# A change to a kernel

A Trainium2 kernel in raw Bass. Each change is traced through the code before it is run; then its result is given, and at the end why.

## The inputs

From the reference program:

~~~python
kernel_name = 'mk_sandwich_d1_jaxref_r4_7f2b18'
~~~

The reference program's inputs, by name, type and shape:

~~~text
L0_attn_x: float32 [16, 1024, 256]
L0_attn_w_qkv: float32 [256, 768]
L0_attn_w_proj: float32 [256, 256]
L0_ffn_W_base: float32 [256, 256]
L0_ffn_b_base: float32 [256]
L0_ffn_Wd1: float32 [8, 256, 64]
L0_ffn_bd1: float32 [8, 64]
L0_ffn_Wd2: float32 [8, 64, 256]
L0_ffn_bd2: float32 [8, 256]
L0_ffn_Wa_down: float32 [8, 256, 64]
L0_ffn_ba_down: float32 [8, 64]
L0_ffn_Wa_up: float32 [8, 64, 256]
L0_ffn_ba_up: float32 [8, 256]
~~~

## The kernel

This version passes the check below. Parts that the changes do not touch are left out, as marked.

~~~python
from contextlib import ExitStack
import concourse.bass as bass
from concourse import mybir
F32 = mybir.dt.float32
F16 = mybir.dt.float16
U32 = mybir.dt.uint32
ALU = mybir.AluOpType
ACT = mybir.ActivationFunctionType
AX = mybir.AxisListType
class Signal:
    def __init__(self, sem, per_batch, unit=1):
        self.sem, self.per_batch, self.unit = sem, per_batch, unit
    def at(self, batch, events):
        return (batch * self.per_batch + events) * self.unit
def first(batch):
    return isinstance(batch, int) and batch == 0
def sandwich_kernel(nc, x, w_qkv, w_proj, W_base, b_base, Wd1, bd1, Wd2, bd2, Wa_down, ba_down, Wa_up, ba_up, out):
    B, N, C = x.shape
    P = 128
    T = N // P
    KC = C // P
    HEADS, M = 16, 64
    D = C // HEADS
    PAIRS = HEADS // 2
    GROUP = N // M
# ... lines 26 to 28 left out
    HALF = N // 2
# ... lines 30 to 38 left out
    with ctx:
        def sb(name, shape, dt=F32):
            return ctx.enter_context(nc.sbuf_tensor(name, shape, dt))
        def sig(name, per_batch, unit=1):
            return Signal(ctx.enter_context(nc.semaphore(name)), per_batch, unit)
        identf = sb("identf", [P, P])
        ident = sb("ident", [P, P], F16)
        onesf = sb("onesf", [P, HD2])
        sel32 = sb("sel32", [P, HD2])
        ones16 = sb("ones16", [P, P], F16)
        pool16 = sb("pool16", [P, P // GROUP], F16)
# ... lines 50 to 62 left out
        wqkv = sb("wqkv", [P, 2, KC, 3 * C], F16)
        wd1 = sb("wd1", [P, 2, KC, EH], F16)
        bd1_2 = sb("bd1_2", [2, EH], F16)
        wbase = sb("wbase", [P, 2, KC, C], F16)
        wdown = sb("wdown", [P, NE, 2, KC, HID], F16)
        bdownT = sb("bdownT", [HID, NE])
        wup = sb("wup", [HID + 1, NE, C])
        wproj = sb("wproj", [P, KC, C])
        R2 = sb("R2", [P, EP, GR])
        m2b2T = sb("m2b2T", [P, KC, NE])
        b2sq = sb("b2sq", [1, NE])
        xin = sb("xin", [P, T, C])
        xin16 = xin[:, :, :].bitcast(F16)
        xtmp = sb("xtmp", [P, T // 2, C])
        xres = sb("xres", [P, T, C])
        yout = sb("yout", [P, T, C])
        stats = sb("stats", [P, 4, T, 6])
        mv = sb("mv", [P, 4, T, 2])
# ... lines 81 to 87 stand in the diff
        QS = sb("QS", [P, PAIRS, N], F16)
        KS = sb("KS", [P, PAIRS, N], F16)
        ao = QS[:, :, :].rearrange("p a n -> p (a n)").bitcast(F32)[:, 0:T * C].rearrange("p (t c) -> p t c", t=T)
        KlB = sb("KlB", [P, PAIRS, P], F16)
        QlB = sb("QlB", [P, PAIRS, P], F16)
        KlC = sb("KlC", [P, PAIRS, M], F16)
        LB = sb("LB", [P, 2, 2, 2, P], F16)
        LC = sb("LC", [P, 2, 2, M], F16)
        V = sb("V", [P, T, PAIRS, HD2])
        E = sb("E", [P, ESLOTS, HALF])
        mx3 = sb("mx3", [P, PAIRS, 2])
        nm3 = sb("nm3", [P, 2, PAIRS])
        F3 = sb("F3", [P, PAIRS, 2], F16)
        F3T = sb("F3T", [2 * PAIRS, P], F16)
        mx1 = sb("mx1", [P, T, HEADS])
        nm1 = sb("nm1", [P, T, PAIRS, 2])
        F1 = sb("F1", [P, T, PAIRS, 4], F16)
# ... lines 105 to 121 left out
        x16 = sb("x16", [P, 2, T, C + 2], F16)
        x2T = sb("x2T", [P, 2, KC, N], F16)
        H = sb("H", [P, 2, T, EH], F16)
# ... lines 125 to 132 left out
        dsel = sb("dsel", [P, 2, KC, HID], F16)
        usel = sb("usel", [HID + 1, C])
        bsel = sb("bsel", [HID, 1])
        hid = sb("hid", [HID + 1, N])
        ringA = [ctx.enter_context(nc.psum_tensor(f"ringA{i}", [P, 512], F32)) for i in range(3)]
        ringF = [ctx.enter_context(nc.psum_tensor(f"ringF{i}", [P, 512], F32)) for i in range(2)]
        NS = [ctx.enter_context(nc.psum_tensor(f"NS{i}", [P, 512], F32)) for i in range(2)]
        KV = ctx.enter_context(nc.psum_tensor("KV", [P, 512], F32))
        USES_A = ([("pk", k) for k in range(4)] + [("kl", 0), ("ql", 0)] + [("pv", k) for k in range(4)]
                  + [("lk", k) for k in range(3)] + [("lq", k) for k in range(2)] + [("pk", k) for k in (4, 5)]
                  + [("m3", k) for k in range(4)] + [("pk", 6), ("m3", 4), ("pk", 7)]
                  + [("m3", k) for k in range(5, 16)] + [("f3", 0)])
        for k in range(16):
# ... lines 146 to 154 stand in the diff
        USES_F += [("pad", 0)] * (len(USES_F) % 2)
        USES_A += [("pad", 0)] * (-len(USES_A) % 3)
        kinds = {}
        for kind, k in USES_A + USES_F + [("sv", 3), ("ss", 3)]:
            kinds[kind] = max(kinds.get(kind, 0), k + 1)
        full = {kind: sig("full_" + kind, n) for kind, n in kinds.items()}
        freed = {kind: sig("freed_" + kind, n) for kind, n in kinds.items()}
        def bank(kind, k):
            if (kind, k) in USES_A:
                return ringA[USES_A.index((kind, k)) % 3]
            if kind == "sv":
                return (NS[0], NS[1], NS[0], KV)[k]
            if kind == "ss" and k != 1:
                return (KV, None, KV, NS[1])[k]
            return ringF[USES_F.index((kind, k)) % 2]
        def last_reader(b, kind, k):
            uses, n = (USES_A, 3) if (kind, k) in USES_A else (USES_F, 2)
            at = uses.index((kind, k))
            if kind in AHEAD:
# ... lines 174 to 177 left out
            while uses[at - n][0] == "pad" or last and uses[at - n][0] in AHEAD:
                at -= n
            kind, k = uses[at - n]
            return freed[kind], b + 1 if kind in AHEAD else b, k + 1
        s_load = sig("weights_loaded", 1, 16)
        s_const = sig("constants_copied", 1, 16)
        s_set = sig("setup_step", 1)
        s_setp = sig("setup_step_pool", 1)
        s_fold = sig("fold_rows_made", 1)
        s_amax = sig("magnitudes", 1)
        s_setpe = sig("setup_step_pe", 1)
        s_apart = ctx.enter_context(nc.semaphore("apart"))
        x_in = sig("x_loaded", 1, 16)
        x_res = sig("x_residual_loaded", 1, 16)
        y_out = sig("y_stored", 1, 16)
        st_done = [sig(f"stats{i}", 2 * T) for i in range(4)]
        rs_done = [sig(f"rstd{i}", 4) for i in range(4)]
# ... lines 195 to 200 stand in the diff
        l_hi = sig("landmark_hi", 2)
        s2_full = sig("s2_full", 1)
        k2 = sig("k2", 5)
        k2e = sig("k2e", 1)
        k2b = sig("k2b", 2)
        k2t_full = sig("k2t_full", 2)
        k2t_blk = sig("k2t_blk", 2)
        ct_full = sig("ct_full", 1)
        cb_full = sig("cb_full", 1)
        dm = sig("dm", 4)
        a0_full = sig("a0_full", 1)
        a0_done = sig("a0_done", 1)
        m3_step = sig("m3_step", 4)
# ... lines 214 to 254 left out
        assert o <= ESLOTS * HALF
# ... lines 256 to 258 left out
        b1hi = small[0:2, EH:2 * EH].bitcast(F16)[:, 0:EH]
# ... lines 260 to 278 left out
        def _(sp):
            load = lambda dst, src: sp.dma_start(dst, src).then_inc(s_load.sem, 16)
            sp.dma_start(xin[:, :, :], x[0, :, :].rearrange("(t p) c -> p t c", p=P)).then_inc(x_in.sem, 16)
            load(f_qkv, chan(w_qkv))
            load(f_base, chan(W_base))
            for k in range(KC):
                load(f_d1[:, k, :].rearrange("p (e h) -> p e h", e=NE), Wd1[:, k * P:(k + 1) * P, :].rearrange("e p h -> p e h"))
                load(f_dn[:, k, :].rearrange("p (e h) -> p e h", e=NE), Wa_down[:, k * P:(k + 1) * P, :].rearrange("e p h -> p e h"))
            load(wproj[:, :, :], chan(w_proj))
            for r in range(2):
                load(f_b1[r:r + 1, :], bd1.rearrange("(a e) h -> a (e h)", a=1))
            load(f_w2, Wd2.rearrange("(q e) h c -> (e h) q c", e=2))
            load(f_b2, bd2)
            load(f_bd, ba_down)
# ... lines 293 to 298 stand in the diff
            sp.dma_start(KS[96:96 + 2 * PAIRS, :, :], KS[0:2 * PAIRS, :, :]).then_inc(s_const.sem, 16)
            sp.wait_ge(s_set.sem, DVE_SETUP)
            tok = lambda t: t.rearrange("(t p) c -> p t c", p=P)
            def residual(b):
                if not first(b):
                    sp.wait_ge(y_done.sem, y_done.at(b - 1, 2))
                    sp.sem_inc(s_apart, 1)
                sp.dma_start(xres[:, :, :], tok(x[b, :, :])).then_inc(x_res.sem, 16)
            def store(b):
# ... lines 308 to 316 stand in the diff
                    if j == 2:
                        if not first(b):
                            sp.wait_ge(x1_done.sem, x1_done.at(b - 1, 2))
                            sp.sem_inc(s_apart, 1)
                    sp.wait_ge(freed["pk"].sem, freed["pk"].at(b, 2 * j + 2))
                    sp.sem_inc(s_apart, 1)
                    S = KS if j < 2 else QS
                    for q in range(4):
                        for a, part in enumerate((0, 1, 0)):
                            sp.dma_start(S[32 * a:32 * a + 32, 4 * (j % 2) + q, :],
                                         stage[32 * q:32 * q + 32, j % 2, part, :]).then_inc(stk[j].sem, 16)
                sp.wait_ge(freed["f3"].sem, freed["f3"].at(b, 1))
                sp.sem_inc(s_apart, 1)
                sp.dma_start(QlB[96:96 + 2 * PAIRS, :, :], F3T[:, :].unsqueeze(1).to_broadcast([2 * PAIRS, PAIRS, P]))\
                    .then_inc(fold3.sem, 16)
# ... lines 332 to 337 stand in the diff
            body(0, True)
            body(1, True)
            with sp.Fori(2, B - 1) as b:
                body(b, True)
            body(B - 1, False)
            store(B - 1)
            sp.wait_ge(y_out.sem, y_out.at(B - 1, 1))
        @block.gpsimd
        def _(pool):
            made = [0]
            def step(ins):
                made[0] += 1
                ins.then_inc(s_setp.sem, 1)
# ... lines 351 to 353 left out
            step(pool.memset(pool16[:, :], 1.0 / GROUP))
            step(affine(pool, pool16[:, :], ALU.is_ge, 0.0, 0, [[-GROUP, P // GROUP]], 1))
            step(affine(pool, pool16[:, :], ALU.is_ge, 0.0, GROUP - 1, [[GROUP, P // GROUP]], -1))
# ... lines 357 to 369 left out
            def inverse_std(b, i, eps):
                pool.wait_ge(st_done[i].sem, st_done[i].at(b, 2 * T))
                pool.sem_inc(s_apart, 1)
                pool.tensor_scalar(vtmp[:, i, :], mv[:, i, :, 1], eps[:, 0:1], None, ALU.add).then_inc(rs_done[i].sem, 1)
                pool.wait_ge(rs_done[i].sem, rs_done[i].at(b, 1))
                pool.sem_inc(s_apart, 1)
                pool.tensor_tensor(rstd[:, i, :], vtmp[:, i, :], neg_half[:, :].to_broadcast([P, T]), ALU.pow).then_inc(rs_done[i].sem, 1)
                pool.wait_ge(rs_done[i].sem, rs_done[i].at(b, 2))
                pool.sem_inc(s_apart, 1)
                pool.tensor_tensor(vtmp[:, i, :], mv[:, i, :, 0], rstd[:, i, :], ALU.mult).then_inc(rs_done[i].sem, 1)
                pool.wait_ge(rs_done[i].sem, rs_done[i].at(b, 3))
                pool.sem_inc(s_apart, 1)
                pool.tensor_scalar(nmr[:, i, :], vtmp[:, i, :], -1.0, None, ALU.mult).then_inc(rs_done[i].sem, 1)
                pool.wait_ge(rs_done[i].sem, rs_done[i].at(b, 4))
                pool.sem_inc(s_apart, 1)
# ... lines 385 to 387 left out
            def norm1(b):
                inverse_std(b, 0, eps_ln)
                for g in range(2):
                    if g:
                        pool.wait_ge(xhi.sem, xhi.at(b, 1))
                        pool.sem_inc(s_apart, 1)
                        pool.wait_ge(xlo.sem, xlo.at(b, 1))
                        pool.sem_inc(s_apart, 1)
                    else:
                        if not first(b):
                            pool.wait_ge(xhi.sem, xhi.at(b - 1, 2))
                            pool.sem_inc(s_apart, 1)
# ... lines 400 to 402 left out
                    pool.wait_ge(xhi.sem, xhi.at(b, g + 1))
                    pool.sem_inc(s_apart, 1)
                    pool.tensor_tensor(xin16[:, g * G:(g + 1) * G, C:2 * C], xtmp[:, :, :],
                                       xin16[:, g * G:(g + 1) * G, 0:C], ALU.subtract).then_inc(xlo.sem, 1)
            def kernel2_blocks(b):
                if not first(b):
                    pool.wait_ge(x2lo.sem, x2lo.at(b - 1, 2))
                    pool.sem_inc(s_apart, 1)
                pool.wait_ge(k2.sem, k2.at(b, 5))
                pool.sem_inc(s_apart, 1)
# ... lines 413 to 415 left out
                pool.sem_inc(s_apart, 1)
# ... lines 417 to 419 left out
                pool.sem_inc(s_apart, 1)
# ... lines 421 to 425 left out
            def norm2(b):
                inverse_std(b, 2, eps_ln)
                if not first(b):
                    pool.wait_ge(y_out.sem, y_out.at(b - 1, 1))
                    pool.sem_inc(s_apart, 1)
                for t in range(T):
                    affine_norm(yout[:, t, :], xres[:, t, :], 2, t).then_inc(xn2.sem, 1)
                for g in range(2):
                    pool.wait_ge(x2hi.sem, x2hi.at(b, g + 1))
                    pool.sem_inc(s_apart, 1)
                    pool.tensor_tensor(x16[:, 1, g * G:(g + 1) * G, 0:C], yout[:, g * G:(g + 1) * G, :],
                                       x16[:, 0, g * G:(g + 1) * G, 0:C], ALU.subtract).then_inc(x2lo.sem, 1)
            def ffn_residual(b):
# ... lines 439 to 441 left out
                for g in range(2):
                    pool.wait_ge(yn.sem, yn.at(b, (g + 1) * G))
                    pool.sem_inc(s_apart, 1)
                    pool.tensor_tensor(yout[:, g * G:(g + 1) * G, :], yout[:, g * G:(g + 1) * G, :],
                                       xres[:, g * G:(g + 1) * G, :], ALU.add).then_inc(y_done.sem, 1)
            def body(b, more):
                if not first(b):
                    norm2(b - 1)
                kernel2_blocks(b)
                if more:
                    norm1(b + 1)
                if not first(b):
# ... lines 454 to 480 left out
            body(B - 1, False)
            norm2(B - 1)
            ffn_residual(B - 1)
        @block.scalar
        def _(act):
            A = nc.scalar.activation
            act.wait_ge(s_setp.sem, POOL_FOLD)
            A(KS[0:2 * PAIRS, :, :], fsel.unsqueeze(2).to_broadcast([2 * PAIRS, PAIRS, N]), ACT.Copy).then_inc(s_fold.sem, 1)
            def take(b, kind, k):
                act.wait_ge(full[kind].sem, full[kind].at(b, k + 1))
                return bank(kind, k)
            def halves1(b, groups):
# ... lines 493 to 506 stand in the diff
                        act.wait_ge(stk[j - 2].sem, stk[j - 2].at(b, 12))
                    for h in range(2):
                        k = 2 * j + h
                        A(stage[:, j % 2, 0, h * HALF:(h + 1) * HALF], take(b, "pk", k)[:, :], ACT.Copy)\
                            .then_inc(pk_hi.sem, 1)
            def landmarks(b):
                for n, kind in enumerate(("kl", "ql")):
                    ps = take(b, kind, 0)[:, 0:2 * M].rearrange("p (g m) -> p g m", g=2)
                    if n == 0:
                        A(LC[:, 0, :, :], ps, ACT.Copy)
                    for h in range(2):
                        ins = A(LB[:, n, 0, :, h * M:(h + 1) * M], ps, ACT.Identity, scale=head_mask[:, h:h + 1])
                    ins.then_inc(l_hi.sem, 1)
            def landmark_stack(b):
                for k in range(2):
                    A(KlB[0:96, :, :].rearrange("p (g q) n -> p q g n", g=2)[:, 2 * k:2 * k + 2, :, :],
                      take(b, "lk", k)[0:96, :].rearrange("p (q g n) -> p q g n", q=2, g=2), ACT.Copy).then_inc(freed["lk"].sem, 1)
                A(KlC[0:96, :, :].rearrange("p (g q) m -> p q g m", g=2),
                  take(b, "lk", 2)[0:96, :].rearrange("p (q g m) -> p q g m", q=4, g=2), ACT.Copy).then_inc(freed["lk"].sem, 1)
                for k in range(2):
                    A(QlB[0:96, :, :].rearrange("p (g q) n -> p q g n", g=2)[:, 2 * k:2 * k + 2, :, :],
                      take(b, "lq", k)[0:96, :].rearrange("p (q g n) -> p q g n", q=2, g=2), ACT.Copy).then_inc(freed["lq"].sem, 1)
            def values(b):
                for k in range(4):
                    A(V[:, 2 * k:2 * k + 2, :, :], take(b, "pv", k)[:, :].rearrange("p (t a d) -> p t a d", t=2, a=PAIRS),
                      ACT.Copy).then_inc(freed["pv"].sem, 1)
            def kernel2_exp(b):
                act.wait_ge(k2.sem, k2.at(b, 2))
                A(K2c[:, :, :], K2c[:, :, :], ACT.Exp, scale=score_scale[:, 0:1]).then_inc(k2e.sem, 1)
            def kernel2_transposed(b):
                for q in range(2):
                    act.wait_ge(k2t_full.sem, k2t_full.at(b, q + 1))
                    A(Bblk[:, 4 * q:4 * q + 4, :], NS[1 - q][:, :].rearrange("p (a n) -> p a n", a=4), ACT.Copy)\
                        .then_inc(k2t_blk.sem, 1)
            def fold_rows3(b):
                A(F3T[:, :], take(b, "f3", 0)[0:2 * PAIRS, :].bitcast(F16)[:, 0:P], ACT.Copy).then_inc(freed["f3"].sem, 1)
            def fold_rows1(b):
                A(F1T, take(b, "f1", 0)[0:4 * PAIRS, :].bitcast(F16), ACT.Copy).then_inc(freed["f1"].sem, 1)
            def exp3(b, k):
                ps = take(b, "s3", k)
                if k >= ESLOTS:
                    act.wait_ge(kv_full.sem, kv_full.at(b, k - ESLOTS + 1))
                A(E[:, k % ESLOTS, :], ps[:, :], ACT.Exp, scale=score_scale[:, 0:1]).then_inc(freed["s3"].sem, 1)
            def exp1(b, k):
                ps = take(b, "s1", k)
                if k == 0:
                    act.wait_ge(kv_full.sem, kv_full.at(b, 2 * T))
                if k >= ESLOTS:
                    act.wait_ge(full["sv"].sem, full["sv"].at(b, (k - ESLOTS) // GP + 1))
                A(E[:, k % ESLOTS, :], ps[:, :], ACT.Exp, scale=score_scale[:, 0:1]).then_inc(freed["s1"].sem, 1)
            def ns_blocks(b, k):
                act.wait_ge((a0_done if k == 0 else ns_x).sem, (a0_done if k == 0 else ns_x).at(b, 1 if k == 0 else 2 * k))
                A(Ablk[0:M, :, 0:M], X[0:M, :, 0:M], ACT.Copy)
                A(Ablk[M:P, :, M:P], X[M:P, :, 0:M], ACT.Copy).then_inc(ns_a.sem, 1)
            def ns_copy(b, k):
                for q in range(2):
                    act.wait_ge(ns_b.sem, ns_b.at(b, 2 * k + q + 1))
                    A(T1[:, 4 * q:4 * q + 4, :], NS[q][:, 0:4 * XA].rearrange("p (a n) -> p a n", a=4), ACT.Copy)\
                        .then_inc(ns_t.sem, 1)
            def attn_out(b, ks):
                for k in ks:
                    A(ao[:, 2 * k:2 * k + 2, :], take(b, "pr", k)[:, :].rearrange("p (t c) -> p t c", t=2), ACT.Copy)\
                        .then_inc(freed["pr"].sem, 1)
            def halves2(b, groups):
                if not first(b):
                    act.wait_ge(full["gr"].sem, full["gr"].at(b - 1, EP))
                for g in groups:
                    act.wait_ge(xn2.sem, xn2.at(b, 4 * g + 4))
                    A(x16[:, 0, 4 * g:4 * g + 4, 0:C], yout[:, 4 * g:4 * g + 4, :], ACT.Copy).then_inc(x2hi.sem, 1)
            def transposed2(b):
                for part, kind in ((0, "x2h"), (1, "x2l")):
                    for k in range(4):
                        A(x2T[:, part, k // 2, (k % 2) * HALF:(k % 2 + 1) * HALF], take(b, kind, k)[:, :], ACT.Copy)\
                            .then_inc(freed[kind].sem, 1)
                A(xsum[:, :], take(b, "xs", 0)[:, 0:KC], ACT.Copy).then_inc(freed["xs"].sem, 1)
            def hidden(b, t):
                A(H[:, 0, t, :], take(b, "h", t)[:, :], ACT.Relu).then_inc(h_hi.sem, 1)
            def adapter(b):
                for k in range(2):
                    if k == 0:
                        act.wait_ge(sel.sem, sel.at(b, 3))
                    A(hid[0:HID, k * HALF:(k + 1) * HALF], take(b, "dn", k)[0:HID, :], ACT.Relu,
                      scale=scale_w[0:HID, 3:4], bias=bsel[:, 0:1]).then_inc(freed["dn"].sem, 1)
            def ffn_out(b, k):
                A(yout[:, 2 * k:2 * k + 2, :], take(b, "ff", k)[:, :].rearrange("p (t c) -> p t c", t=2), ACT.Copy)\
                    .then_inc(freed["ff"].sem, 1)
            def body(b, more):
                ffn = not first(b)
# ... lines 595 to 620 left out
                for k in range(5):
                    ns_copy(b, k)
                    if ffn and k == 4:
                        adapter(b - 1)
                    if 1 <= k < 4:
                        exp1(b, 2 * k - 2)
                        exp1(b, 2 * k - 1)
                    ns_blocks(b, k + 1)
                    if k == 3:
                        exp1(b, 6)
                        exp1(b, 7)
                    if more and k < 2:
                        halves1(b + 1, (k,))
                if ffn:
                    for k in range(4):
# ... lines 636 to 650 stand in the diff
                body(b, True)
            body(B - 1, False)
            halves2(B - 1, (0, 1))
            transposed2(B - 1)
            for t in range(T):
                hidden(B - 1, t)
            adapter(B - 1)
            for k in range(4):
                ffn_out(B - 1, k)
        @block.tensor
        def _(pe):
            MM = nc.tensor.matmul
            TR = nc.tensor.transpose
# ... lines 664 to 673 left out
            for q in range(EP):
                for k in range(KC):
                    MM(ringF[0][:, q * P:(q + 1) * P], f_w2T[:, k, q, :], f_w2T[:, k, q, :], start=k == 0, stop=k == KC - 1)
            for q in range(EP):
                for k in range(KC):
                    MM(ringF[1][:, q * NE:(q + 1) * NE], f_w2T[:, k, q, :], b2T[:, k, :], start=k == 0, stop=k == KC - 1)
            for k in range(KC):
                ins = MM(NS[1][0:1, 0:NE], onesf[:, 0:1], b2s[:, k, :], start=k == 0, stop=k == KC - 1)
            ins.then_inc(s_setpe.sem, 1)
            PASSES = ((0, 0), (1, 0), (0, 1))
            def three(dst, left, right):
                n = 0
                for k in range(KC):
                    for a, c in PASSES:
                        ins = MM(dst, left(a, k), right(c, k), start=n == 0, stop=n == 3 * KC - 1)
                        n += 1
                return ins
            def done(ins, kind):
                ins.then_inc(full[kind].sem, 1)
            def get(b, kind, k):
                reader, batch, events = last_reader(b, kind, k)
# ... lines 695 to 718 stand in the diff
                    ps = get(b, "lk", k)
                    for i in range(2):
                        q = 2 * k + i
                        for a, part in enumerate((0, 0, 1)):
                            ins = MM(ps[32 * a:32 * a + 32, i * 2 * P:(i + 1) * 2 * P], ident[:, 32 * q:32 * q + 32],
                                     LB[:, 0, part, :, :].rearrange("p g n -> p (g n)"), start=True, stop=True)
                    done(ins, "lk")
                ps = get(b, "lk", 2)
                for q in range(4):
                    for a, part in enumerate((0, 1, 0)):
                        ins = MM(ps[32 * a:32 * a + 32, q * P:(q + 1) * P], ident[:, 32 * q:32 * q + 32],
                                 LC[:, part, :, :].rearrange("p g m -> p (g m)"), start=True, stop=True)
                done(ins, "lk")
                pe.wait_ge(freed["ql"].sem, freed["ql"].at(b, 1))
                for k in range(2):
                    ps = get(b, "lq", k)
                    for i in range(2):
                        q = 2 * k + i
                        for a, part in enumerate((0, 0, 1)):
                            ins = MM(ps[32 * a:32 * a + 32, i * 2 * P:(i + 1) * 2 * P], ident[:, 32 * q:32 * q + 32],
                                     LB[:, 1, part, :, :].rearrange("p g n -> p (g n)"), start=True, stop=True)
                    done(ins, "lq")
            def tokens(b, ks):
                for k in ks:
                    j, h = k // 2, k % 2
# ... lines 744 to 753 stand in the diff
                    ps = get(b, kind, 0)
                    for g in range(2):
                        ins = three(ps[:, g * M:(g + 1) * M], lambda a, kc: wqkv[:, a, kc, c0 + g * P:c0 + (g + 1) * P],
                                    lambda a, kc: xlT[:, a, kc, :])
                    done(ins, kind)
                for k in range(4):
# ... lines 760 to 766 stand in the diff
            def kernel2_scores(b):
                pe.wait_ge(freed["lk"].sem, freed["lk"].at(b, 3))
                pe.wait_ge(freed["lq"].sem, freed["lq"].at(b, 2))
                if not first(b):
                    pe.wait_ge(th_done.sem, th_done.at(b - 1, 3))
                for p in range(PAIRS):
                    ins = MM(NS[0][:, p * M:(p + 1) * M], QlB[0:96, p, :], KlC[0:96, p, :], start=True, stop=True)
                ins.then_inc(s2_full.sem, 1)
            def kernel2_transpose(b):
                pe.wait_ge(k2b.sem, k2b.at(b, 1))
                if not first(b):
                    pe.wait_ge(th_done.sem, th_done.at(b - 1, 4))
# ... lines 779 to 785 left out
            def first_iterate(b):
                pe.wait_ge(dm.sem, dm.at(b, 3))
                MM(NS[1][:, 256:256 + PAIRS], Wt[0:PAIRS, 0, :], identf[0:PAIRS, 0:PAIRS],
                   start=True, stop=True).then_inc(cb_full.sem, 1)
                pe.wait_ge(k2b.sem, k2b.at(b, 2))
                for p in range(PAIRS):
                    ins = MM(NS[0][:, p * M:(p + 1) * M], Bblk[:, p, :], K2Tc[:, p, :], start=True, stop=True)
                ins.then_inc(a0_full.sem, 1)
            def maxima3(b, k):
# ... lines 795 to 799 left out
                ps = get(b, "m3", k)
                done(MM(ps[:, :], QlB[0:96, p, :], KS[0:96, p, h * HALF:(h + 1) * HALF], start=True, stop=True), "m3")
            def maxima1(b, k):
# ... lines 803 to 805 left out
                ps = get(b, "m1", k)
                for i in range(4):
                    p = 4 * h + i
                    ins = MM(ps[:, i * P:(i + 1) * P], QS[0:96, p, t * P:(t + 1) * P], KlB[0:96, p, :], start=True, stop=True)
                done(ins, "m1")
            def fold3_transpose(b):
                pe.wait_ge(m3_step.sem, m3_step.at(b, 4))
                done(TR(get(b, "f3", 0)[0:2 * PAIRS, :].bitcast(F16)[:, 0:P], F3[:, :, :].rearrange("p a j -> p (a j)"),
                        ident[:, :]), "f3")
            def fold1_transpose(b):
                pe.wait_ge(m1_step.sem, m1_step.at(b, 3))
                ps = get(b, "f1", 0)[0:4 * PAIRS, :].bitcast(F16)
                for t in range(T):
                    ins = TR(ps[:, t * P:(t + 1) * P], F1[:, t, :, :].rearrange("p a j -> p (a j)"), ident[:, :])
                done(ins, "f1")
            def scores3(b, k):
# ... lines 822 to 824 left out
                ps = get(b, "s3", k)
                rows = 96 + 2 * PAIRS
                for j in range(GP):
                    p = g * GP + j
                    ins = MM(ps[:, j * P:(j + 1) * P], KS[0:rows, p, t * P:(t + 1) * P], QlB[0:rows, p, :], start=True, stop=True)
                done(ins, "s3")
            def sum_values(b, k):
                g, t = k // T, k % T
                pe.wait_ge(freed["s3"].sem, freed["s3"].at(b, k + 1))
                if k == 0:
                    pe.wait_ge(freed["pv"].sem, freed["pv"].at(b, 4))
                    if not first(b):
                        pe.wait_ge(w_done.sem, w_done.at(b - 1, 3))
                for i in range(2):
                    for j in range(GP):
                        p = g * GP + j
                        ins = MM(KV[32 * j:32 * j + 32, (2 * g + i) * P:(2 * g + i + 1) * P], onesf[:, :] if i else V[:, t, p, :],
# ... lines 842 to 849 left out
            def scores1(b, k):
# ... lines 851 to 853 left out
                ps = get(b, "s1", k)
                done(MM(ps[:, :], KlB[:, p, :], QS[:, p, h * HALF:(h + 1) * HALF], start=True, stop=True), "s1")
            def ns_first(b, k):
# ... lines 857 to 860 left out
                for q in range(2):
                    for p in range(4 * q, 4 * q + 4):
                        ins = MM(NS[q][:, (p % 4) * XA:(p % 4 + 1) * XA], Ablk[:, p, :], X[:, p, :], start=True, stop=True)
                    ins.then_inc(ns_full.sem, 1)
            def ns_second(b, k):
                for q in range(2):
                    pe.wait_ge(ns_t.sem, ns_t.at(b, 2 * k + q + 1))
                    for p in range(4 * q, 4 * q + 4):
                        ins = MM(NS[q][:, (p % 4) * XA:(p % 4 + 1) * XA], Bblk[:, p, :], T1[:, p, :], start=True, stop=True)
                    ins.then_inc(ns_full.sem, 1)
            def thin(b, i, with_ffn):
# ... lines 872 to 877 left out
                for p in range(PAIRS):
                    left = K2blk if i == 3 else Ablk
                    right = X[:, p, M:XA] if i == 0 else Z[:, i - 1, p, :]
                    ins = MM(NS[i % 2][:, p * D:(p + 1) * D], left[:, p, :], right, start=True, stop=True)
# ... lines 882 to 885 left out
            def tiled(dst, left, i):
                for j in range(GP):
                    ins = MM(dst[32 * j:32 * j + 32, :], left(j), E[:, (GP * i + j) % ESLOTS, :], start=True, stop=True)
                return ins
            def sum_exponentials(b, i):
# ... lines 891 to 895 left out
                done(tiled(bank("ss", i), lambda j: sel32[:, :], i), "ss")
            def attend(b, i):
# ... lines 898 to 903 left out
                done(tiled(bank("sv", i), lambda j: Yblk[:, (i % 2) * GP + j, :], i), "sv")
            def output_projection(b, ks):
                for k in ks:
                    if k % 2 == 0:
                        pe.wait_ge(freed["sv"].sem, freed["sv"].at(b, 2 + k))
                    ps = get(b, "pr", k)
                    for i in range(2):
                        t = 2 * k + i
                        for kc in range(KC):
                            ins = MM(ps[:, i * C:(i + 1) * C], svT[:, kc, t * P:(t + 1) * P], wproj[:, kc, :],
                                     start=kc == 0, stop=kc == KC - 1)
                    done(ins, "pr")
            def transpose2(b, part, k):
                ready = (x2hi, x2lo)[part]
                if k == 0:
                    pe.wait_ge(ready.sem, ready.at(b, 2))
                kind = ("x2h", "x2l")[part]
                ps = get(b, kind, k)
                for i in range(4):
                    ins = MM(ps[:, i * P:(i + 1) * P], x16[:, part, 4 * (k % 2) + i, (k // 2) * P:(k // 2 + 1) * P],
                             ident[:, :], start=True, stop=True)
                done(ins, kind)
            def channel_sums(b):
                ps = get(b, "xs", 0)
                for k in range(KC):
                    n = 0
                    for t in range(T):
                        for part in range(2):
                            ins = MM(ps[:, k:k + 1], x16[:, part, t, k * P:(k + 1) * P], ones16[:, 0:1],
                                     start=n == 0, stop=n == 2 * T - 1)
                            n += 1
                done(ins, "xs")
            def hidden(b, t):
                if t == 0:
                    pe.wait_ge(freed["x2h"].sem, freed["x2h"].at(b, 4))
                ps = get(b, "h", t)
                MM(ps[:, :], ones16[0:2, :], bd1_2[:, :], start=True, stop=False)
                n = 0
                for kc in range(KC):
                    for a, c in PASSES:
                        ins = MM(ps[:, :], x2T[:, a, kc, t * P:(t + 1) * P], wd1[:, c, kc, :], start=False, stop=n == 5)
                        n += 1
                done(ins, "h")
            def gram(b, q, tiles):
                if q == 0 and 0 in tiles:
                    pe.wait_ge(freed["h"].sem, freed["h"].at(b, T))
                ps = get(b, "gr", q) if 0 in tiles else bank("gr", q)
                own = slice(q * P, (q + 1) * P)
                for t in tiles:
                    first, last = t == 0, t == T - 1
                    for i, (a, dst, src) in enumerate((
# ... lines 955 to 957 left out
                        ins = MM(dst, H[:, a, t, own], src, start=first and i == 0, stop=last and i >= 4, skip_group_check=True)
                if T - 1 in tiles:
                    done(ins, "gr")
            def losses(b):
                pe.wait_ge(ax.sem, ax.at(b, 1))
                pe.wait_ge(freed["xs"].sem, freed["xs"].at(b, 1))
                ps = get(b, "ls", 0)
                MM(ps[0:1, 0:NE], onesf[:, 0:1], accx[:, :, :].rearrange("p q e -> p (q e)"), start=True, stop=False)
                for k in range(KC):
                    ins = MM(ps[0:1, 0:NE], xsum[:, k:k + 1], m2b2T[:, k, :], start=False, stop=k == KC - 1)
                done(ins, "ls")
            def adapter(b):
                pe.wait_ge(sel.sem, sel.at(b, 3))
                for k in range(2):
                    ps = get(b, "dn", k)
                    done(three(ps[0:HID, :], lambda a, kc: dsel[:, a, kc, :],
                               lambda a, kc: x2T[:, a, kc, k * HALF:(k + 1) * HALF]), "dn")
            def ffn_bank(b, k):
                if k:
                    get(b, "ff", k)
                else:
                    pe.wait_ge(freed["dn"].sem, freed["dn"].at(b, 2))
            def ffn_part(b, k, i, part):
                t = 2 * k + i
                reg = bank("ff", k)[:, i * C:(i + 1) * C]
                for n in range(2 * part, 2 * part + 2):
                    kc, (a, c) = n // 3, PASSES[n % 3]
                    if n < 3 * KC:
                        MM(reg, x2T[:, a, kc, t * P:(t + 1) * P], wbase[:, c, kc, :], start=n == 0, stop=False)
                    elif n == 3 * KC:
                        ins = MM(reg, hid[:, t * P:(t + 1) * P], usel[:, :], start=False, stop=True)
                        if i == 1:
                            done(ins, "ff")
# ... lines 991 to 995 left out
            def body(b, more):
                ffn_too = not first(b)
# ... lines 998 to 1059 left out
                    thin(b, i, ffn_too and i > 0)
                    if i == 0:
                        sum_exponentials(b, 1)
                attend(b, 0)
                for k in range(8, 11):
                    scores1(b, k)
                attend(b, 1)
                for k in range(11, 14):
                    scores1(b, k)
                sum_exponentials(b, 2)
                for k in range(14, 16):
                    scores1(b, k)
                attend(b, 2)
# ... lines 1073 to 1085 stand in the diff
            body(1, True)
            with pe.Fori(2, B - 1) as b:
                body(b, True)
            body(B - 1, False)
            for part in range(2):
                for k in range(4):
                    transpose2(B - 1, part, k)
            channel_sums(B - 1)
            for t in range(T):
                hidden(B - 1, t)
            for q in range(EP):
                gram(B - 1, q, range(T))
            losses(B - 1)
# ... lines 1099 to 1102 left out
        def _(dve):
# ... lines 1104 to 1111 left out
            def token_statistics(b, i, src, ready, per, tiles):
                for t in tiles:
                    if t % per == 0:
                        dve.wait_ge(ready.sem, ready.at(b, t // per + 1))
                    V_.bn_stats(stats[:, i, t, :], src[:, t, :]).then_inc(st_done[i].sem, 1)
            def aggregate(b, i):
                dve.wait_ge(st_done[i].sem, st_done[i].at(b, T))
                dve.sem_inc(s_apart, 1)
# ... lines 1120 to 1123 left out
            step(V_.tensor_copy(ident[:, :], identf[:, :]))
# ... lines 1125 to 1186 left out
            step(V_.tensor_scalar(b2sq[:, :], NS[1][0:1, 0:NE], float(N), None, ALU.mult))
            assert made[0] == DVE_SETUP, made[0]
            def take(b, kind, k):
                dve.wait_ge(full[kind].sem, full[kind].at(b, k + 1))
                return bank(kind, k)
            def statistics(b, i, src, ready, per):
                token_statistics(b, i, src, ready, per, range(T))
# ... lines 1194 to 1200 left out
            def pooled(b):
                dve.wait_ge(xl_hi.sem, xl_hi.at(b, 1))
                V_.tensor_tensor(xlT[:, 1, :, :], take(b, "pl", 0)[:, 0:P].rearrange("p (k m) -> p k m", k=KC),
                                 xlT[:, 0, :, :], ALU.subtract).then_inc(freed["pl"].sem, 1)
            def staged(b, ks):
                for k in ks:
                    j, h = k // 2, k % 2
                    dve.wait_ge(pk_hi.sem, pk_hi.at(b, k + 1))
                    cols = slice(h * HALF, (h + 1) * HALF)
                    V_.tensor_tensor(stage[:, j % 2, 1, cols], bank("pk", k)[:, :], stage[:, j % 2, 0, cols],
                                     ALU.subtract).then_inc(freed["pk"].sem, 1)
            def landmarks(b):
                for n, kind in enumerate(("kl", "ql")):
                    dve.wait_ge(l_hi.sem, l_hi.at(b, n + 1))
                    ps = bank(kind, 0)[:, 0:2 * M].rearrange("p (g m) -> p g m", g=2)
# ... lines 1216 to 1251 left out
            def maxima3(b, k):
                V_.reduce_max(mx3[:, k // 2, k % 2:k % 2 + 1], take(b, "m3", k)[:, :], AX.X).then_inc(freed["m3"].sem, 1)
# ... lines 1254 to 1262 left out
            def maxima1(b, k):
                h, t = k // T, k % T
                V_.reduce_max(mx1[:, t, 8 * h:8 * h + 8], take(b, "m1", k)[:, :].rearrange("p (a m) -> p a m", a=8), AX.X)\
# ... lines 1266 to 1328 left out
            def invert_sums(b, i, part):
                cols = slice((i // 2) * HALF + part * HALF // 2, (i // 2) * HALF + (part + 1) * HALF // 2)
                if part == 0:
                    dve.wait_ge(full["ss"].sem, full["ss"].at(b, i + 1))
                ins = V_.reciprocal(svT[:, i % 2, cols], bank("ss", i)[:, part * HALF // 2:(part + 1) * HALF // 2])
                if part:
                    ins.then_inc(freed["ss"].sem, 1)
            def attended(b, i):
                half = svT[:, i % 2, (i // 2) * HALF:(i // 2 + 1) * HALF]
                dve.wait_ge(freed["ss"].sem, freed["ss"].at(b, i + 1))
                V_.tensor_tensor(half, half, take(b, "sv", i)[:, :], ALU.mult).then_inc(freed["sv"].sem, 1)
            def hidden(b, t):
                dve.wait_ge(h_hi.sem, h_hi.at(b, t + 1))
                V_.scalar_tensor_tensor(out=H[:, 1, t, :], in0=bank("h", t)[:, :], scalar=0.0, in1=H[:, 0, t, :],
# ... lines 1343 to 1352 left out
            def gram(b, q):
                if q == 0:
                    if not first(b):
# ... lines 1356 to 1358 left out
                V_.tensor_tensor_reduce(out=take(b, "gr", q)[:, 0:GR], in0=bank("gr", q)[:, 0:GR], in1=R2[:, q, :], scale=1.0, scalar=0.0,
# ... lines 1360 to 1366 left out
            def route(b):
                V_.scalar_tensor_tensor(out=negl[:, :], in0=take(b, "ls", 0)[0:1, 0:NE], scalar=-1.0, in1=b2sq[:, :],
                                        op0=ALU.mult, op1=ALU.subtract).then_inc(freed["ls"].sem, 1)
                dve.wait_ge(freed["ls"].sem, freed["ls"].at(b, 1))
                dve.sem_inc(s_apart, 1)
                V_.max(top8[:, :], negl[:, :]).then_inc(rt.sem, 1)
                dve.wait_ge(rt.sem, rt.at(b, 1))
                dve.sem_inc(s_apart, 1)
                V_.max_index(idx8[:, :], top8[:, :], negl[:, :]).then_inc(rt.sem, 1)
                dve.wait_ge(rt.sem, rt.at(b, 2))
                dve.sem_inc(s_apart, 1)
# ... lines 1378 to 1382 left out
            def body(b, more):
                ffn = not first(b)
                pooled(b)
# ... lines 1386 to 1402 left out
                for k in range(16):
# ... lines 1404 to 1410 left out
                    if more and k in (1, 3, 5, 7):
                        token_statistics(b + 1, 0, xin, x_in, T, range(k - 1, k + 1))
                    if more and k == 8:
# ... lines 1414 to 1460 left out
                statistics(b, 1, ao, freed["pr"], 2)
# ... lines 1462 to 1497 left out
~~~

## The check

Each version is built for the chip and then run in the instruction-level simulator with its race detector on. The run must end, and the outputs must be finite and agree with the reference within bounds. A version can fail by a data race, a semaphore race, a deadlock, NaN or inf, wrong values, a read of memory that it has not written, or a refusal by the build. The simulator fills memory that was never written with NaN and refuses most reads of bytes that still belong to an earlier tile. The race detector takes semaphore waits and drains, with what follows from them, as order. Queue order serves between TensorE's matmuls and transposes, except in the row-tile case below; on another engine it does not order a compute instruction's write after an earlier compute instruction's read, whatever the distance. It also counts as data races, when nothing orders them, two engines on one PSUM bank and 32-partition quadrant, reads included; two matmuls from different row tiles of one tiling mode into one bank and quadrant; and two Pool instructions in which different Q7 cores both read or both write the same 16 partitions, the cores being counted from each operand's start partition. A wait on an engine's compute instruction covers its earlier compute instructions. Most reads of SBUF or PSUM bytes last written under another tensor's name are refused, padding included.

## Change 1, to the kernel above

~~~diff
--- before.py
+++ after.py
@@ -81,7 +81,7 @@
         rstd = sb("rstd", [P, 4, T])
         nmr = sb("nmr", [P, 4, T])
         vtmp = sb("vtmp", [P, 4, T])
-        xT = sb("xT", [P, 2, KC, N], F16)
+        xT = sb("xT", [P, T, 2, KC, P], F16)
         xlT = sb("xlT", [P, 2, KC, M], F16)
         stage = sb("stage", [P, 2, 2, N], F16)
         svT = stage[:, :, :, :].rearrange("p a b n -> p (a b n)").bitcast(F32).rearrange("p (k n) -> p k n", k=KC)
@@ -146,9 +146,8 @@
             USES_A += [("m1", k), ("s3", k)]
         USES_A += [("f1", 0)]
         USES_A += [("s1", k) for k in range(8)] + [("ss", 1)] + [("s1", k) for k in range(8, 16)]
-        USES_A += [("pr", 0), ("pr", 1)] + [("xTh", k) for k in range(4)] + [("pr", 2), ("pr", 3)]
-        USES_A += [("xTl", k) for k in range(4)] + [("pl", 0)]
-        AHEAD = ("xTh", "xTl", "pl")
+        USES_A += [("pr", k) for k in range(4)] + [("pl", 0)]
+        AHEAD = ("pl",)
         USES_F = ([("x2h", k) for k in range(4)] + [("x2l", k) for k in range(4)] + [("xs", 0), ("h", 0)]
                   + [("h", k) for k in range(1, T)] + [("gr", k) for k in range(EP)] + [("ls", 0)]
                   + [("dn", k) for k in range(2)] + [("ff", k) for k in range(4)])
@@ -195,6 +194,7 @@
         xn1 = sig("xn1", 2)
         xhi = sig("xhi", 2)
         xlo = sig("xlo", 2)
+        xt_in = sig("x_transposed", 2, 16)
         xl_hi = sig("xl_hi", 1)
         pk_hi = sig("pk_hi", 8)
         stk = [sig(f"stack{j}", 12, 16) for j in range(4)]
@@ -293,6 +293,12 @@
             load(wup[0:HID, :, :], Wa_up.rearrange("e r c -> r e c"))
             load(wup[HID:HID + 1, :, :], ba_up.rearrange("(a e) c -> a e c", a=1))
             load(f_bb, b_base.rearrange("(a c) -> a c", a=1))
+            def first_transposes():
+                for g in range(2):
+                    sp.wait_ge(xlo.sem, xlo.at(0, g + 1))
+                    sp.dma_start_transpose(xT[:, 4 * g:4 * g + 4, :, :, :].rearrange("p t a k n -> p (t a k) n"),
+                                           xin16[:, 4 * g:4 * g + 4, :].rearrange("p t c -> p (t c)")).then_inc(xt_in.sem, 16)
+            first_transposes()
             sp.wait_ge(s_setp.sem, POOL_CONSTS)
             sp.dma_start(KlB[96:128, :, :], KlB[0:4 * PAIRS, :, :]).then_inc(s_const.sem, 16)
             sp.wait_ge(s_fold.sem, 1)
@@ -308,9 +314,22 @@
                 sp.wait_ge(y_done.sem, y_done.at(b, 2))
                 sp.sem_inc(s_apart, 1)
                 sp.dma_start(tok(out[b, :, :]), yout[:, :, :]).then_inc(y_out.sem, 16)
+            def transposes(b):
+                if not first(b):
+                    sp.wait_ge(full["pk"].sem, full["pk"].at(b - 1, 8))
+                    sp.sem_inc(s_apart, 1)
+                    sp.wait_ge(full["pv"].sem, full["pv"].at(b - 1, 4))
+                    sp.sem_inc(s_apart, 1)
+                for g in range(2):
+                    sp.wait_ge(xlo.sem, xlo.at(b, g + 1))
+                    sp.sem_inc(s_apart, 1)
+                    sp.dma_start_transpose(xT[:, 4 * g:4 * g + 4, :, :, :].rearrange("p t a k n -> p (t a k) n"),
+                                           xin16[:, 4 * g:4 * g + 4, :].rearrange("p t c -> p (t c)")).then_inc(xt_in.sem, 16)
             def body(b, more):
                 if more:
                     sp.wait_ge(full["pl"].sem, full["pl"].at(b, 1))
+                    sp.sem_inc(s_apart, 1)
+                    sp.wait_ge(xt_in.sem, xt_in.at(b, 2))
                     sp.sem_inc(s_apart, 1)
                     sp.dma_start(xin[:, :, :], tok(x[b + 1, :, :])).then_inc(x_in.sem, 16)
                 for j in range(4):
@@ -332,6 +351,8 @@
                 sp.wait_ge(freed["f1"].sem, freed["f1"].at(b, 1))
                 sp.sem_inc(s_apart, 1)
                 sp.dma_start(QS[96:128, :, :], F1T.unsqueeze(1).to_broadcast([4 * PAIRS, PAIRS, N])).then_inc(fold1.sem, 16)
+                if more:
+                    transposes(b + 1)
                 if not first(b):
                     store(b - 1)
                 residual(b)
@@ -493,14 +514,9 @@
                 for g in groups:
                     act.wait_ge(xn1.sem, xn1.at(b, g + 1))
                     A(xin16[:, 4 * g:4 * g + 4, 0:C], xtmp[:, :, :], ACT.Copy).then_inc(xhi.sem, 1)
-            def transposed1(b, part):
-                kind = ("xTh", "xTl")[part]
-                for k in range(4):
-                    A(xT[:, part, k // 2, (k % 2) * HALF:(k % 2 + 1) * HALF], take(b, kind, k)[:, :], ACT.Copy)\
-                        .then_inc(freed[kind].sem, 1)
-                if part:
-                    A(xlT[:, 0, :, :], take(b, "pl", 0)[:, 0:P].rearrange("p (k m) -> p k m", k=KC), ACT.Copy)\
-                        .then_inc(xl_hi.sem, 1)
+            def pooled(b):
+                A(xlT[:, 0, :, :], take(b, "pl", 0)[:, 0:P].rearrange("p (k m) -> p k m", k=KC), ACT.Copy)\
+                    .then_inc(xl_hi.sem, 1)
             def staged(b, js):
                 for j in js:
                     if j >= 2:
@@ -636,15 +652,11 @@
                         ffn_out(b - 1, k)
                 for k in range(ESLOTS, 2 * ESLOTS):
                     exp1(b, k)
-                attn_out(b, (0, 1))
+                attn_out(b, range(4))
                 if more:
-                    transposed1(b + 1, 0)
-                attn_out(b, (2, 3))
-                if more:
-                    transposed1(b + 1, 1)
+                    pooled(b + 1)
             halves1(0, (0, 1))
-            for part in range(2):
-                transposed1(0, part)
+            pooled(0)
             body(0, True)
             body(1, True)
             with act.Fori(2, B - 1) as b:
@@ -695,24 +707,17 @@
                 if not (isinstance(batch, int) and batch < 0):
                     pe.wait_ge(reader.sem, reader.at(batch, events))
                 return bank(kind, k)
-            def transpose1(b, part):
-                ready, kind = ((xhi, "xTh"), (xlo, "xTl"))[part]
-                pe.wait_ge(ready.sem, ready.at(b, 2))
-                for k in range(4):
-                    ps = get(b, kind, k)
-                    c0 = part * C + (k // 2) * P
-                    for i in range(4):
-                        ins = MM(ps[:, i * P:(i + 1) * P], xin16[:, 4 * (k % 2) + i, c0:c0 + P], ident[:, :], start=True, stop=True)
-                    done(ins, kind)
-                if part:
-                    ps = get(b, "pl", 0)
-                    for k in range(KC):
-                        for t in range(T):
-                            for h in range(2):
-                                ins = MM(ps[:, k * M + 8 * t:k * M + 8 * t + 8],
-                                         xin16[:, t, h * C + k * P:h * C + (k + 1) * P], pool16[:, :],
-                                         start=h == 0, stop=h == 1)
-                    done(ins, "pl")
+            def pool_tokens(b):
+                pe.wait_ge(xhi.sem, xhi.at(b, 2))
+                pe.wait_ge(xlo.sem, xlo.at(b, 2))
+                ps = get(b, "pl", 0)
+                for k in range(KC):
+                    for t in range(T):
+                        for h in range(2):
+                            ins = MM(ps[:, k * M + 8 * t:k * M + 8 * t + 8],
+                                     xin16[:, t, h * C + k * P:h * C + (k + 1) * P], pool16[:, :],
+                                     start=h == 0, stop=h == 1)
+                done(ins, "pl")
             def landmark_stacks(b):
                 pe.wait_ge(freed["kl"].sem, freed["kl"].at(b, 1))
                 for k in range(2):
@@ -744,10 +749,9 @@
                     c0 = (C if j < 2 else 0) + (j % 2) * P
                     ps = get(b, "pk", k) if k else bank("pk", 0)
                     done(three(ps[:, :], lambda a, kc: wqkv[:, a, kc, c0:c0 + P],
-                               lambda a, kc: xT[:, a, kc, h * HALF:(h + 1) * HALF]), "pk")
+                               lambda a, kc: xT[:, 4 * h:4 * h + 4, a, kc, :]), "pk")
             def project(b):
-                pe.wait_ge(freed["xTh"].sem, freed["xTh"].at(b, 4))
-                pe.wait_ge(freed["xTl"].sem, freed["xTl"].at(b, 4))
+                pe.wait_ge(xt_in.sem, xt_in.at(b, 2))
                 tokens(b, range(4))
                 pe.wait_ge(freed["pl"].sem, freed["pl"].at(b, 1))
                 for kind, c0 in (("kl", C), ("ql", 0)):
@@ -760,7 +764,7 @@
                     ps = get(b, "pv", k)
                     for i in range(2):
                         t = 2 * k + i
-                        ins = three(ps[:, i * C:(i + 1) * C], lambda a, kc: xT[:, a, kc, t * P:(t + 1) * P],
+                        ins = three(ps[:, i * C:(i + 1) * C], lambda a, kc: xT[:, t, a, kc, :],
                                     lambda a, kc: wqkv[:, a, kc, 2 * C:3 * C])
                     done(ins, "pv")
                 landmark_stacks(b)
@@ -1073,13 +1077,10 @@
                 sum_exponentials(b, 3)
                 output_projection(b, (0, 1))
                 attend(b, 3)
-                if more:
-                    transpose1(b + 1, 0)
                 output_projection(b, (2, 3))
                 if more:
-                    transpose1(b + 1, 1)
-            for part in range(2):
-                transpose1(0, part)
+                    pool_tokens(b + 1)
+            pool_tokens(0)
             pe.wait_ge(s_set.sem, DVE_SETUP)
             pe.wait_ge(s_const.sem, 32)
             body(0, True)
~~~

### Trace

1. Hunks in order. (a) `xT` becomes `[P, T, 2, KC, P]` F16; same bytes (8·2·2·128 = 4096 elements). (b) `USES_A` loses `xTh` and `xTl`, and `AHEAD` becomes `("pl",)`; this renumbers the tail of ring A. (c) New semaphore `xt_in`, two events of 16 per batch. (d) SP gains `first_transposes()` before its `s_setp` wait. (e) SP gains `transposes(b)`, and the load of `xin` also waits on `xt_in`. (f) SP body calls `transposes(b + 1)` after the fold1 copy. (g) ACT `transposed1` shrinks to `pooled`. (h) ACT tail becomes `attn_out(range(4))`, then `pooled`. (i) PE `transpose1` shrinks to `pool_tokens`. (j) `tokens` reads the new `xT` layout, and `project` waits on `xt_in` instead of `freed["xTh"]` and `freed["xTl"]`. (k) The `pv` operand is re-indexed. (l) The PE tail order changes.

2. Layout of the transpose. KC = 2 (`stop=n == 5`), so C = 256, T = 8, N = 1024. The source `xin16[:, 4g:4g+4, :]` is [128, 2048] F16, and the destination is [128, 16, 128]. Source column j·128+n with j = t·4 + a·2 + k equals t·512 + a·256 + k·128 + n, which is the hi/lo (a) and channel-block (k) order of xin16. Block j lands as channel by token. Every later read `xT[:, t, a, kc, :]` matches. The 2-byte dtype, 128 partitions, SBUF destination and SP queue meet the limits in the Trainium skill's "DMA: Bandwidth & Descriptors". All transposes are on SP, so there is one stream.

3. The moving operand `xT[:, 4 * h:4 * h + 4, a, kc, :]` is [128, 4, 128], and the token step is 512 elements. It streams 512 columns into a 512-column bank. Free dims after dim 0 are plain steps, so the hardware form is legal. Whether the builder compares ranks is not printed.

4. Does `transposes(b+1)` overwrite `xT` while it is read? Readers in batch b are pk 0..7 and pv 0..3. The lines `full["pk"].at(b - 1, 8)` and `full["pv"].at(b - 1, 4)`, called with b+1, cover all of them. Sources: `xlo.at(b, g + 1)` is a Pool increment, and Pool had waited for `xhi.at(b, g + 1)`, so both halves of tokens 4g..4g+3 are written. The next `xin` load waits for `full["pl"]` and `xt_in.at(b, 2)`, so both readers are done.

5. Could increments from different DMAs meet an `xt_in` wait early? Waits are only for at(b, 2): 32, 64, 96. Each is the full total of everything issued so far. Batch b+1's transposes are issued after SP's own wait for batch b and after pk 8 of b, which PE reaches past its wait. No mixture.

6. Could SP block? `first_transposes` needs xlo(0), hence Pool norm1(0), ACT `halves1(0)` and DVE statistics. All weight loads are issued earlier. ACT needs `POOL_FOLD`, then issues `s_fold` itself. PE's `s_const` wait comes after `pool_tokens(0)`. Parts of Pool and DVE setup are left out, but no printed wait closes a cycle. In the body, `transposes(b+1)` precedes `store(b-1)`; norm1(b+1) is ahead of the FFN residual in Pool's body, and halves1(b+1) needs nothing from `store`. No cycle appears.

7. Ring A must be renumbered by hand. pk 0-3: 0..3; kl, ql: 4, 5; pv: 6..9; lk: 10..12; lq: 13, 14; pk 4, 5: 15, 16; m3 0-3: 17..20; pk 6, m3 4, pk 7: 21..23; m3 5-15: 24..34; f3: 35. The 16 pairs m1, s3 take 36..67. f1 is 68; s1 0-7 are 69..76; ss 1 is 77; s1 8-15 are 78..85.
Before the change: pr 0, 1 at 86, 87; xTh at 88..91; pr 2, 3 at 92, 93; xTl at 94..97; pl at 98. Length 99, no pad. pl was in ringA[2].
After: pr at 86..89, pl at 90, and two pads at 91 and 92 for length 93. 90 % 3 = 0, so pl is in ringA[0].

8. Who takes ringA[0] next? `("pk", 0)` is index 0, ringA[0]. The code is `ps = get(b, "pk", k) if k else bank("pk", 0)`, so k = 0 takes the bank with no wait on its last reader. In the old version the bank's previous use was index 96, xTl 2, and `project` covered it by `pe.wait_ge(freed["xTl"].sem, ...at(b, 4))`. That wait is gone. What replaces it is `pe.wait_ge(xt_in.sem, xt_in.at(b, 2))`, which reports SP's transposes and says nothing about readers of pl.

9. Does something else order the pl readers ahead? They are ACT `pooled` (`A(xlT[:, 0, :, :], take(b, "pl", 0)...)`, incrementing `xl_hi`) and DVE `pooled`, which reads the same bank and increments `freed["pl"]`. PE waits on `freed["pl"].at(b, 1)` only after `tokens(b, range(4))`. First trip: PE issues `pool_tokens(0)`, waits `s_set`, `s_const` 32 and `xt_in` 32, then pk 0 starts with `start=True` over all 512 columns of ringA[0]. `s_set` ends DVE setup; DVE `pooled(0)` comes after that in its body. So DVE's read of columns 0..127 is ordered by none of these waits. ACT's `pooled(0)` increments only `xl_hi`, which PE does not wait on here.
Middle trip: `pool_tokens(b+1)` ends PE's body b, and project(b+1) follows. xt_in(b+1) can have been complete long before, since SP transposes from the middle of body b. ACT first has `attn_out(b, range(4))`, then `pooled`; DVE comes after that. PE runs into pk 0 at once.

10. Would pk 1 and pk 2 help? They are issued later, and their predecessors skip the pads (91 and 92) back to pr 2 and pr 3. They do not cover pk 0. The Trainium skill's "PSUM — Partial Sum Buffer" makes even a same-bank, same-quadrant access by two engines a collision; here a write also replaces data still to be read.

11. Other places: `pool_tokens` reads pool16, covered by the Pool wait on `xlo`. With `get(b, "pl", 0)`, the previous use at 87 is pr 1; part of `last_reader` is left out.

12. Weighing: layout, transposes, `xt_in` and `xT` reuse hold. The fault is pk 0 writing ringA[0] with nothing ordering it after the ACT and DVE reads of pl, from batch 0 on and on every schedule. Clobbered landmark values would be a consequence, met after the race report. A builder refusal of the transpose or the 3-D operand remains a small risk. Forecast: a data race on a PSUM bank.

Verdict before the run: it fails with a data race (chance of passing: 4 in 100).

### Result

The version failed with a data race.

~~~text
PsumBankConflict: PSUM bank conflict (core 0): PE WRITE(ringA0) and the earlier DVE READ(ringA0) both use PSUM bank 0, partitions 0-31, and nothing orders them: the earlier instruction is DVE instruction #78 and engine PE is only synchronized with DVE instructions through #77.
Prior Instruction I-7595 : DVE TensorTensor wait:S[full_pl]>=1 out=[dt.float16@xlT_set+128:[[256, 128], [1, 128]]] in=[dt.float32@ringA0_set:[[512, 128], [1, 128]], dt.float16@xlT_set:[[256, 128], [1, 128]]] op=AluOpType.subtract  update:S[freed_pl]++1
Current Instruction I-2315 :  PE Matmult wait:S[x_transposed]>=32 out=[dt.float32@ringA0_set:[[512, 128], [1, 512]]] in=[dt.float16@xT_set:[[4096, 128], [512, 4], [1, 128]], dt.float16@wqkv_set+256:[[3072, 128], [1, 128]]] start_tensor_calc=True stop_tensor_calc=False tile_size=(128, 128) tile_position=(0, 0) 
~~~

## Trying a fix

Steps 8 and 9 already found this fault. The message's DVE TensorTensor #78 is `pooled`, reading columns 0..127 of `ringA0`; the PE Matmult is `pk` 0, held only by `x_transposed` >= 32, with PE synchronized through #77. A repair can put `freed["pl"]` ahead of that write.

~~~diff
--- before.py
+++ after.py
@@ -752,7 +752,7 @@
                                lambda a, kc: xT[:, 4 * h:4 * h + 4, a, kc, :]), "pk")
             def project(b):
+                pe.wait_ge(freed["pl"].sem, freed["pl"].at(b, 1))
                 pe.wait_ge(xt_in.sem, xt_in.at(b, 2))
                 tokens(b, range(4))
-                pe.wait_ge(freed["pl"].sem, freed["pl"].at(b, 1))
                 for kind, c0 in (("kl", C), ("ql", 0)):
                     ps = get(b, kind, 0)
~~~

DVE raises `freed["pl"]` on its own read and waits for `xl_hi` first, so the moved wait also orders ACT's read before `pk` 0. `pk` 1 and 2 look back past the pads to `pr` 2 and 3. No cycle appears, since DVE's `pooled` needs only `pl` and ACT. The risks left are a fault hidden behind the first report, in the transpose's element order or in the left-out part of `last_reader`. Chance of passing: 82 in 100.

The patched version passed the check.

The pass confirms that PE's wait on `freed["pl"]` before `pk` 0 closes the fault, and the build and the simulator show no second one; the patched version was not run on a chip. It cures the fault and keeps the whole change. The overlap of `pk` 0 to 2 with the `pl` reads goes. The forecast's "needs only `pl` and ACT" is too narrow: DVE must also finish its previous body, whose `statistics(b, 1, ao, freed["pr"], 2)` waits on `freed["pr"]`. Much of that body is left out, so the absence of a cycle rests on the run and not on the printed lines.

## Why change 1 failed

The deciding rule is in the check and in the Trainium skill's "PSUM — Partial Sum Buffer": two engines on one bank and quadrant must be ordered. In the passing kernel `pl` was at index 98, in `ringA[2]`, and the last use of `ringA[0]` was `xTl` 2. `project` waited for `freed["xTl"]` at 4, which made the shortcut for `pk` 0 safe. Change 1 moved `pl` to index 90, in `ringA[0]`, and removed that wait, so `pk` 0 wrote the bank with nothing ordering it after the reads of `pl`. A chip is exposed to a collision and to overwritten pool sums; not run.

The trace in hindsight. The forecast of the trace was right. Steps 7 to 9 decided it, and they hold. Step 6 rested partly on left-out Pool and DVE lines, and step 11 left part of `last_reader` open. The patched version's pass settles, for build and simulator, the doubts of steps 3 and 12 about the transpose and the three-dimensional moving operand, as well as the absence of a deadlock. The message names the DVE read alone. ACT's read was just as unordered before `pk` 0, and the moved wait covers it, since DVE waits for `xl_hi` before it raises `freed["pl"]`.

To carry over. When a change removes entries from a rotating list of PSUM uses, recompute which use now precedes each bank's first use, and check any shortcut that skips the reader wait against the waits removed with those entries.
